# Two nucleus-pruned graph attention layers, then edge attention, over 3327 nodes

A Trainium2 kernel in raw Bass, and a series of changes to it. Each change is traced through the code, then its result is given.

The kernel runs as a sequence of phases: `phase_h`, `layer_step` for layer 0 and layer 1, `phase_mid` and `phase_edges`. Each phase is a block with one program per engine: `sp` and `pool` issue most DMAs, `pe` multiplies into PSUM banks, and `act` and `dve` evacuate the banks and compute on tiles of 128 nodes, 26 tiles in all. Inside a block only semaphores order the engines, and the engines meet at a barrier when a block ends. Semaphores made by `sem` are then reset by `pool` in `cleared`, while those in `kept_in` live through both layers. Layer 0 also prepares layer 1's queries and keys: `act` and `dve` put fp16 high and low parts into the two slots of `kq16`, and DMAs spread each tile to `qs1`, `kh1` and `kl1`, counted on `kq_spread` for tiles 0 to 23 and on `kq_last` for tiles 24 and 25.

## The inputs

The reference program's inputs, by name, type and shape:

~~~text
x: float32 [3327, 256]
adj: float32 [3327, 3327]
L0_gnn_W1: float32 [256, 64]
L0_gnn_W2: float32 [64, 64]
L0_gnn_W3: float32 [256, 64]
L0_gnn_U1: float32 [2, 256, 256]
L0_gnn_U2: float32 [2, 256, 256]
L0_gnn_U3: float32 [2, 256, 256]
L0_gnn_gamma: float32 [256]
L0_gnn_beta: float32 [256]
L1_gnn_weight: float32 [256, 256]
L1_gnn_bias: float32 [256]
L1_gnn_node_w: float32 [256, 1]
L1_gnn_edge_w: float32 [256, 256]
~~~

## The kernel

This version passes the check below. Parts that the changes do not touch are left out, as marked.

~~~python
from contextlib import ExitStack
import numpy as np
import concourse.bass as bass
from concourse import mybir
ALU = mybir.AluOpType
ACT = mybir.ActivationFunctionType
F32 = mybir.dt.float32
F16 = mybir.dt.float16
BF16 = mybir.dt.bfloat16
I8 = mybir.dt.int8
AX = mybir.AxisListType
P = 128
N = 3327
NT = -(-N // P)
NPAD = NT * P
D = 256
DA = 64
KC = D // P
HALF = NT // 2
CH = 512
NCH = -(-N // CH)
NPAIR = NT // 2
GRP = 4
NGRP = -(-NT // GRP)
EPS = 1e-5
P_NUC = 0.9
NEG_BIG = -9000000000000000.0
BISECT = 19
LOG_STEP = 8.0
LEAST = 0.9 * (1 - P_NUC) / N
HROW = D + 1 + NT
TRIPLES = -(-NT // 3)
BEATS = 2 * BISECT + 2
LAST = TRIPLES - 1
FIRST_PART = 10
APART = 14
HALVES = 8 * NT // LAST
MARGIN = 2.0 ** -19
PIECES = (0, 7, 14, 20, 26)
NPIECE = len(PIECES) - 1
class Own:
    def __init__(self, eng, sem):
        self.eng, self.sem, self.base, self.n = eng, sem, 0, 0
    def start(self, base):
        self.base, self.n = base, 0
# ... lines 46 to 49 left out
def chunk_width(c):
    return min(CH, N - c * CH)
def group_blocks(q):
    return range(GRP * q, min(GRP * q + GRP, NT))
def program(nc, x, adjT, adjR, W1T, W2, W3, U1, U2, U3, gamma, beta, weight, bias, edge_w, ident_in, out):
    with ExitStack() as ctx:
        def scratch(name, shape):
            return nc.dram_tensor(name, shape, F32, kind="Internal").ap()
# ... lines 58 to 63 left out
        psum = [ctx.enter_context(nc.psum_tensor(f"bank{b}", [P, CH], F32)) for b in range(8)]
        def sb_in(stack):
            return lambda name, shape, dt: stack.enter_context(nc.sbuf_tensor(name, shape, dt))
        def sem_in(stack):
            held = []
            def sem(name):
                held.append(stack.enter_context(nc.semaphore(name)))
                return held[-1]
            def cleared():
                with nc.Block() as block:
                    @block.gpsimd
                    def _(pool):
                        for s in held:
                            pool.sem_clear(s)
            return sem, cleared
        sb = sb_in(ctx)
        ident = sb("ident", [P, P], F32)
        rinv = sb("rinv", [P, NT], F32)
        cinv = sb("cinv", [P, NT], F32)
        csum = sb("csum", [P, NT], F32)
        with ExitStack() as l0:
            sb0 = sb_in(l0)
            later = [sb0(n, [P, NPAD], F16) for n in ("qs1", "kh1", "kl1")]
            kept_in = {n: l0.enter_context(nc.semaphore("s0_" + n)) for n in ("xt_stored", "su_stored", "zu_stored")}
            with ExitStack() as s0:
                sbs = sb_in(s0)
                qs, kh2, kl2 = (sbs(n, [P, NPAD], F16) for n in ("qs0", "kh0", "kl0"))
                wkq = sbs("wkq", [P, KC, P], F32)
                hb = sbs("hb", [P, NT, HROW], F32)
                phase_h(nc, sem_in, psum, sb_in, locals())
                layer_step(nc, sem_in, psum, sb_in, 0, (qs, kh2, kl2), hb, hb, locals())
            held = ctx.enter_context(ExitStack())
            def kept(name, shape):
                return held.enter_context(nc.sbuf_tensor(name, shape, F32, side="right"))
            xab = kept("xab", [P, NT, D])
            last_row = kept("last_row", [P, NPAD])
            last_wT = kept("last_wT", [P, 2, CH])
            last_xa = kept("last_xa", [P, 2, D])
            last_rk = kept("last_rk", [P, 6])
# ... lines 103 to 106 left out
        with ExitStack() as l1:
# ... lines 108 to 113 left out
            adj_in = [l1.enter_context(nc.semaphore(f"e_adj_in{i}")) for i in range(3)]
# ... lines 115 to 117 left out
def phase_h(nc, sem_in, psum, sb_in, env):
# ... lines 119 to 121 left out
    BATCH = (0, 2, 6, 10, 14, 18, 22, 26)
    NB = len(BATCH) - 1
    psW, psX, psK = psum[0], psum[1:4], psum[4:8]
    with ExitStack() as c:
# ... lines 126 to 129 left out
        q16 = sb("q16", [P, 4, P], F16)
        wq2 = sb("wq2", [P, KC, P], F32)
        wk2 = sb("wk2", [P, KC, P], F32)
        w1t = sb("w1t", [DA, D], F32)
        w2 = sb("w2", [DA, DA], F32)
        stat = sb("h_stat", [P, NT, 6], F32)
        mv = sb("h_mv", [P, NT, 2], F32)
        ve, inv, cor, nmr, power = (sb("h_" + n, [P, NT], F32) for n in ("ve", "inv", "cor", "nmr", "power"))
        x_in = [sem(f"h_x_in{i}") for i in range(NB)]
        S = {n: sem("h_" + n) for n in (
            "ident_in", "w12_in", "wk_in", "own_dve", "own_pool", "moments", "roots_ready", "consts", "h_ready", "w12_done", "w12_ready",
            "xt_done", "xt_ready", "qk_done", "k_high", "q_high", "qk_low", "q_kept")}
        c.callback(cleared)
        block = c.enter_context(nc.Block())
        @block.sync
        def _(sp):
            def load(i):
                tiles = slice(BATCH[i], BATCH[i + 1])
                sp.dma_start(xs[:, tiles, :], x[:, tiles, :]).then_inc(x_in[i], 16)
            load(0)
            load(1)
            sp.dma_start(ident[:], ident_in).then_inc(S["ident_in"], 16)
            sp.dma_start(w1t[:], W1T).then_inc(S["w12_in"], 16)
            sp.dma_start(w2[:], W2).then_inc(S["w12_in"], 16)
            for half in range(2):
                sp.dma_start(wk2[:, :, half * DA:(half + 1) * DA],
                             W3.rearrange("(c p) n -> p c n", p=P)).then_inc(S["wk_in"], 16)
            sp.dma_start(wkq[:, :, 0:DA], W3.rearrange("(c p) n -> p c n", p=P)).then_inc(S["wk_in"], 16)
            for i in range(2, NB):
                load(i)
        @block.gpsimd
        def _(pool):
            own = Own(pool, S["own_pool"])
            def inverse_roots(i):
                k = slice(BATCH[i], BATCH[i + 1])
                pool.wait_ge(S["moments"], BATCH[i + 1])
                r, v, w = inv[:, k], ve[:, k], cor[:, k]
                own.link(nc.gpsimd.tensor_scalar(v, mv[:, k, 1], EPS, None, ALU.add))
                own.link(nc.gpsimd.tensor_tensor(r, v, power[:, k], ALU.pow))
                for _ in range(2):
                    own.link(nc.gpsimd.tensor_tensor(w, r, r, ALU.mult))
                    own.link(nc.gpsimd.tensor_tensor(w, w, v, ALU.mult))
                    own.link(nc.gpsimd.tensor_scalar(w, w, -0.5, 1.5, ALU.mult, ALU.add))
                    own.link(nc.gpsimd.tensor_tensor(r, r, w, ALU.mult))
                own.link(nc.gpsimd.tensor_tensor(nmr[:, k], mv[:, k, 0], r, ALU.mult))
                nc.gpsimd.tensor_scalar(nmr[:, k], nmr[:, k], -1.0, None, ALU.mult).then_inc(S["roots_ready"], 1)
            def keep(t):
                pool.wait_ge(S["q_high"], t + 1)
                nc.gpsimd.tensor_copy(qs[0:DA, t * P:(t + 1) * P], q16[0:DA, t % 4, :]).then_inc(S["q_kept"], 1)
            own.link(nc.gpsimd.memset(power[:], -0.5))
            for i in range(NB + 2):
                if i < NB:
                    inverse_roots(i)
                if i >= 2:
                    for t in range(BATCH[i - 2], BATCH[i - 1]):
                        keep(t)
        @block.vector
        def _(dve):
            own = Own(dve, S["own_dve"])
            def statistics(i):
                dve.wait_ge(x_in[i], 16)
                for t in range(BATCH[i], BATCH[i + 1]):
                    own.link(nc.vector.bn_stats(stat[:, t], xs[:, t]))
                for t in range(BATCH[i], BATCH[i + 1]):
                    nc.vector.bn_aggr(mv[:, t], stat[:, t]).then_inc(S["moments"], 1)
            def low_parts(t):
                cols = slice(t * P, (t + 1) * P)
                dve.wait_ge(S["k_high"], t + 1)
                dve.wait_ge(S["q_high"], t + 1)
                nc.vector.tensor_tensor(kl2[:, cols], psK[t % 4][:, 0:P], kh2[:, cols], ALU.subtract)
                nc.vector.tensor_tensor(qs[DA:P, cols], psK[t % 4][DA:P, P:2 * P], q16[DA:P, t % 4, :], ALU.subtract).then_inc(S["qk_low"], 1)
            statistics(0)
            statistics(1)
            nc.vector.memset(hb[:, :, D:D + 1], 1.0).then_inc(S["consts"], 1)
            nc.vector.memset(hb[:, :, D + 1:HROW], 0.0).then_inc(S["consts"], 1)
            for i in range(NB):
                if i + 2 < NB:
                    statistics(i + 2)
                for t in range(BATCH[i], BATCH[i + 1]):
                    low_parts(t)
        @block.scalar
        def _(act):
            def positive(t):
                batch = next(i for i in range(NB) if BATCH[i + 1] > t)
                act.wait_ge(S["roots_ready"], batch + 1)
                nc.scalar.activation(hb[:, t, 0:D], xs[:, t], ACT.Relu, scale=inv[:, t:t + 1], bias=nmr[:, t:t + 1]).then_inc(S["h_ready"], 1)
            def columns(t):
                act.wait_ge(S["xt_done"], t + 1)
                if t >= 2:
                    act.wait_ge(S["qk_done"], t - 1)
                nc.scalar.activation(xT[:, t % 2], psX[t % 3][:, 0:D].rearrange("p (c n) -> p c n", c=KC), ACT.Copy).then_inc(S["xt_ready"], 1)
            def high_parts(t):
                act.wait_ge(S["qk_done"], t + 1)
                nc.scalar.activation(kh2[:, t * P:(t + 1) * P], psK[t % 4][:, 0:P], ACT.Copy).then_inc(S["k_high"], 1)
                if t >= 4:
                    act.wait_ge(S["qk_low"], t - 3)
                    act.wait_ge(S["q_kept"], t - 3)
                nc.scalar.activation(q16[:, t % 4, :], psK[t % 4][:, P:2 * P], ACT.Copy).then_inc(S["q_high"], 1)
            act.wait_ge(S["w12_done"], 1)
            for half in (wq2[:, :, 0:DA], wq2[:, :, DA:P], wkq[:, :, DA:P]):
                nc.scalar.activation(half, psW[:, 0:KC * DA].rearrange("p (c n) -> p c n", c=KC), ACT.Copy).then_inc(S["w12_ready"], 1)
            for t in range(NT + 3):
                if t < NT:
                    positive(t)
                if 1 <= t <= NT:
                    columns(t - 1)
                if t >= 3:
                    high_parts(t - 3)
        @block.tensor
        def _(pe):
            def turn(t):
                pe.wait_ge(S["h_ready"], t + 1)
                if t >= 3:
                    pe.wait_ge(S["xt_ready"], t - 2)
                for k in range(KC):
                    last = nc.tensor.transpose(psX[t % 3][:, k * P:(k + 1) * P], hb[:, t, k * P:(k + 1) * P], ident[:])
                last.then_inc(S["xt_done"], 1)
            def project(t):
                pe.wait_ge(S["xt_ready"], t + 1)
                if t >= 4:
                    pe.wait_ge(S["qk_low"], t - 3)
                for n, w in enumerate((wk2, wq2)):
                    for k in range(KC):
                        last = nc.tensor.matmul(psK[t % 4][:, n * P:(n + 1) * P], w[:, k, :], xT[:, t % 2, k, :], start=(k == 0), stop=(k == KC - 1))
                last.then_inc(S["qk_done"], 1)
            pe.wait_ge(S["w12_in"], 32)
            for k in range(KC):
                last = nc.tensor.matmul(psW[:, k * DA:(k + 1) * DA], w1t[:, k * P:(k + 1) * P], w2[:], start=True, stop=True)
            last.then_inc(S["w12_done"], 1)
            pe.wait_ge(S["ident_in"], 16)
            for t in range(NT + 2):
                if t < NT:
                    turn(t)
                if t == 2:
                    pe.wait_ge(S["wk_in"], 48)
                    pe.wait_ge(S["w12_ready"], 3)
                if t >= 2:
                    project(t - 2)
def due(b, start, stop, count):
    def before(x):
        return min(max(x - start, 0), stop - start) * count // (stop - start)
    return range(before(b), before(b + 1))
def roles(g):
    return [r for r in (0, 1, 2) if 3 * g + r < NT]
def load_order(g):
    return [r for r in ((1, 0) if g == LAST else (2, 0, 1)) if r in roles(g)]
def home(g, r):
    return 3 * (g % 2) + (2 - r if g == LAST else (r + g // 2) % 3)
def rate(it):
    if it + 1 < BISECT:
        up = 2.0 ** (LOG_STEP / 2 ** (it + 1))
        return up, 1.0 / up
    return 1.0 - MARGIN, 2.0 ** (-LOG_STEP / 2 ** it) * (1.0 - MARGIN)
def layer_step(nc, sem_in, psum, sb_in, s, qk, s_op, a_op, env):
# ... lines 284 to 287 left out
    SW = D * (s + 1)
    SN = SW + (1 - s)
    SX = NT if s == 0 else 0
    tag = f"s{s}_"
    NSLAB = 2 if s else 3
    RSX, RXA = (1, 2) if s else (6, 3)
    TURN, STRIDE = 21, 5
    psL, psT, psA, psS = psum[0:2], psum[2:4], psum[4:6], psum[6:8]
    LOADS = [(g, r) for g in range(TRIPLES) for r in load_order(g)]
    DONE = [(g, r) for g in range(TRIPLES) for r in roles(g)]
    USES = []
    ITEMS = ("turn", "su", "zu", "qk") if s == 0 else ()
# ... lines 300 to 305 left out
    PLACE = {use: v for v, use in enumerate(USES)}
    def sweeps(g, b):
        return [HALVES * g + h for h in due(b, 12 if s == 1 and g == 0 else 3, BEATS - 1, HALVES)] if g < LAST else []
    SWEPT = {}
# ... lines 310 to 318 left out
    with ExitStack() as c:
        sb = sb_in(c)
        sem, cleared = sem_in(c)
        rows = [env["last_row"] if s == 1 and h == home(LAST, 1) else sb(f"{tag}rows{h}", [P, NPAD], F32) for h in range(6)]
        dump = sb(tag + "dump", [P, NPAD], BF16)
        adump = sb(tag + "adump", [P, N], I8)
# ... lines 325 to 334 left out
        S = {n: sem(tag + n) for n in (
            "lg_done", "lg_free", "nb_ready", "exp_done", "w_ready", "rk_ready", "tr_done", "ev_done", "ax_done",
            "acc_free", "slab_used", "sa_free", "rows_zero", "a_eval", "a_begun", "a_over", "a_sgn", "a_fac", "a_mid",
            "weights")}
        if s == 0:
            strip = sb("strip", [P, 2, 7 * P], F32)
            strip_in = [sem(f"strip_in{i}") for i in range(2)]
            parts = sb("parts", [P, NT, 1 + NT], F32)
            u3 = sb("s0_u3", [P, KC, 2 * D], F32)
            xT = sb("s0_xT", [P, 2 * KC, P], F32)
            su_out = sb("s0_su_out", [P, 2 * D], F32)
            zu_out = sb("s0_zu_out", [P, 2 * D], F32)
            kq16 = sb("s0_kq16", [P, 2, 2, P], F16)
            S.update(env["kept_in"])
            wkq = env["wkq"]
            kq_spread = [sem(f"s0_kq_spread{i}") for i in range(2)]
            qs1, kh1, kl1 = env["later"]
            S.update({n: sem(tag + n) for n in (
                "col_done", "csum_done", "rsum_ready", "rinv_ready", "turned", "xt_ready", "su_done", "su_taken",
                "zu_done", "zu_taken", "qk_done", "kq_high", "kq_low", "kq_last")})
        else:
            xT = sb("s1_xT", [P, 2, D], F32)
            xt_in = [sem(f"s1_xt_in{i}") for i in range(2)]
            x2_in = [sem(f"s1_x2_in{i}") for i in range(NPIECE)]
            S.update({n: sem(tag + n) for n in (
                "xab_in", "c_own", "cinv_ready", "x2_ready", "xb_laid", "xb_added", "front_added", "back_added")})
            xa_added = [sem(f"{tag}xa_added{i}") for i in range(2)]
        slab_in = [sem(f"{tag}slab_in{i}") for i in range(NSLAB)]
        mass_done = [sem(f"{tag}mass{r}") for r in range(2)]
        begun, mid_ready, hit_ready = ([sem(f"{tag}{n}{r}") for r in range(2)] for n in ("begun", "mid", "hit"))
        def st(t, g, r):
            k = 3 * (g % 2) + r
            return t[:, k:k + 1]
        def row(g, r):
            return rows[home(g, r)][:, 0:N]
# ... lines 370 to 377 left out
        def spread_high(queue, t, done):
            cols = slice(t * P, (t + 1) * P)
            queue.wait_ge(S["kq_high"], t + 1)
            for to, rows_of in ((kh1[0:DA, cols], slice(0, DA)), (kh1[DA:P, cols], slice(0, DA)), (qs1[0:DA, cols], slice(DA, P))):
                queue.dma_start(to, kq16[rows_of, t % 2, 0, :]).then_inc(done, 16)
        def spread_low(queue, t, done):
            cols = slice(t * P, (t + 1) * P)
            queue.wait_ge(S["kq_low"], t + 1)
            for to, rows_of in ((kl1[0:DA, cols], slice(0, DA)), (kl1[DA:P, cols], slice(0, DA)), (qs1[DA:P, cols], slice(DA, P))):
                queue.dma_start(to, kq16[rows_of, t % 2, 1, :]).then_inc(done, 16)
# ... lines 388 to 390 left out
        def _(sp):
            def strips(i):
                t, p = divmod(i, NPIECE)
                n = PIECES[p + 1] - PIECES[p]
                if i >= NSLAB:
                    sp.wait_ge(S["slab_used"], i - NSLAB + 1)
                sp.dma_start(slab[:, i % NSLAB, 0:n, :], adjT[t, :, PIECES[p]:PIECES[p + 1], :]).then_inc(slab_in[i % NSLAB], 16)
                if s == 0:
                    if i >= 2:
                        sp.wait_ge(S["slab_used"], i - 1)
                    sp.dma_start(strip[:, i % 2, 0:n * P], adjR[t, :, PIECES[p] * P:PIECES[p + 1] * P]).then_inc(strip_in[i % 2], 16)
                elif p == 0:
                    if t >= 2:
                        sp.wait_ge(S["slab_used"], NPIECE * (t - 1))
                    sp.dma_start(xT[:, t % 2], sxT_d[t]).then_inc(xt_in[t % 2], 16)
            if s == 1:
                for n in ("xt_stored", "su_stored", "zu_stored"):
                    sp.wait_ge(env["kept_in"][n], 16 * NT)
                for p in range(NPIECE):
                    tiles = slice(PIECES[p], PIECES[p + 1])
                    sp.dma_start(s_op[:, tiles, :], su_d[tiles].rearrange("t p d -> p t d")).then_inc(x2_in[p], 16)
            for i in range(NSLAB):
                strips(i)
            sp.dma_start(u12[:, :, 0:D], w2d(U1[1 - s])).then_inc(S["weights"], 16)
            sp.dma_start(u12[:, :, D:2 * D], w2d(U2[1 - s])).then_inc(S["weights"], 16)
            if s == 0:
                for k in range(2):
                    sp.dma_start(u3[:, :, k * D:(k + 1) * D], w2d(U3[k])).then_inc(S["weights"], 16)
            else:
                sp.dma_start(a_op[:], zu_d[:, :, D:2 * D].rearrange("t p d -> p t d")).then_inc(S["xab_in"], 16)
            for i in range(NSLAB, NPIECE * NT):
                strips(i)
            if s == 0:
                for t in range(3 * LAST, NT):
                    spread_high(sp, t, S["kq_last"])
                    spread_low(sp, t, S["kq_last"])
                sp.wait_ge(S["kq_last"], 96 * len(roles(LAST)))
        @block.gpsimd
        def _(pool):
            def add_swept(t):
                pool.wait_ge(S["sa_free"], 2 * t + 2)
                pool.dma_start(zu_d[t, :, 0:D], sx_out[:, 0, 0:D], accum_op=ALU.add).then_inc(S["front_added"], 16)
                pool.wait_ge(S["front_added"], 16 * (t + 1))
                pool.dma_start(zu_d[t, :, 0:D], sx_out[:, 0, D:2 * D], accum_op=ALU.add).then_inc(S["back_added"], 16)
            def add_attended(f):
                pool.wait_ge(S["acc_free"], f + 1)
                pool.wait_ge(S["back_added"], 16 * (f + 1))
                pool.dma_start(zu_d[f, :, 0:D], xa_out[:, f % 2], accum_op=ALU.add).then_inc(xa_added[f % 2], 16)
            if s == 0:
                for t in range(3 * LAST):
                    spread_high(pool, t, kq_spread[t % 2])
                    spread_low(pool, t, kq_spread[t % 2])
                for i in range(2):
                    pool.wait_ge(kq_spread[i], 96 * (3 * LAST // 2))
            else:
                pool.dma_start(env["xb_d"], env["x"]).then_inc(S["xb_laid"], 16)
                pool.wait_ge(S["xb_laid"], 16)
                pool.dma_start(env["xb_d"], env["beta"].unsqueeze(1).to_broadcast([P, NT, D]), accum_op=ALU.add).then_inc(S["xb_added"], 16)
                pool.wait_ge(env["kept_in"]["zu_stored"], 16 * NT)
                for g in range(TRIPLES):
                    for b in range(2 * BISECT):
                        for n in attends_out(g, b):
                            add_attended(n)
                        for t in SWEPT.get((g, b), []):
                            add_swept(t)
                add_attended(3 * LAST)
                pool.wait_ge(S["back_added"], 16 * NT)
                pool.wait_ge(S["xb_added"], 16)
                for i in range(2):
                    pool.wait_ge(xa_added[i], 16 * (NT // 2 - i))
        @block.scalar
        def _(act):
# ... lines 463 to 467 left out
            def begin(g, r):
                act.wait_ge(S["exp_done"], LOADS.index((g, r)) + 1)
                nc.scalar.activation(st(target, g, 2), st(Z, g, r), ACT.Copy, scale=2.0 * P_NUC - 1.0).then_inc(S["a_begun"], 1)
                nc.scalar.activation(st(mid, g, 2), st(Z, g, r), ACT.Copy, scale=-LEAST * 2.0 ** LOG_STEP).then_inc(S["a_begun"], 1)
                act.wait_ge(S["a_begun"], 2 * (g + 1))
            def sides(g, it):
                up, down = rate(it)
                last = -1.0 if it + 1 == BISECT else 1.0
                nc.scalar.activation(fac[:], st(mid, g, 2), ACT.Copy, scale=last * (down - up) / 2).then_inc(S["a_fac"], 1)
                nc.scalar.activation(mean[:], st(mid, g, 2), ACT.Copy, scale=last * (down + up) / 2).then_inc(S["a_fac"], 1)
            def above(g, n):
                act.wait_ge(S["a_eval"], 2 * n + 1)
# ... lines 480 to 488 left out
            def evacuate(n):
                w = P * len(group_blocks(n % NGRP))
                act.wait_ge(S["tr_done"], n + 1)
                if n >= 2:
                    act.wait_ge(S["ax_done"], n - 1)
                nc.scalar.activation(wT[:, n % 2, 0:w], bank_of("quad", n)[:, 0:w], ACT.Copy).then_inc(S["ev_done"], 1)
            def attended(f):
                act.wait_ge(S["ax_done"], NGRP * (f + 1))
# ... lines 497 to 499 left out
                if s == 1 and f >= RXA:
                    act.wait_ge(xa_added[f % 2], 16 * (f // 2))
                nc.scalar.activation(xa_out[:, f % RXA], psA[f % 2][:, 0:D], ACT.Copy, scale=rk[:, f % 6:f % 6 + 1]).then_inc(S["acc_free"], 1)
            def swept(t):
                act.wait_ge(S["slab_used"], NPIECE * (t + 1))
# ... lines 505 to 509 left out
                if s == 0:
                    nc.scalar.activation(parts[:, t, :], psS[t % 2][:, D:SN + NT], ACT.Copy).then_inc(S["col_done"], 1)
                    nc.scalar.activation(sx_out[:, t % RSX], psS[t % 2][:, 0:SW], ACT.Copy).then_inc(S["sa_free"], 1)
                else:
                    act.wait_ge(S["cinv_ready"], 1)
# ... lines 515 to 517 left out
            def columns(t):
                act.wait_ge(S["turned"], t + 1)
                if t >= 1:
                    act.wait_ge(S["qk_done"], t)
                    act.wait_ge(S["xt_stored"], 16 * t)
                nc.scalar.activation(xT[:], bank_of("turn", t).rearrange("p (c n) -> p c n", n=P), ACT.Copy).then_inc(S["xt_ready"], 1)
            def send_columns(t):
                act.wait_ge(S["xt_ready"], t + 1)
                act.dma_start(sxT_d[t], flat(xT[:, 0:KC, :])).then_inc(S["xt_stored"], 16)
            def mixed(t):
                act.wait_ge(S["su_done"], t + 1)
                act.wait_ge(S["rinv_ready"], t // 3 + 1)
                if t >= 1:
                    act.wait_ge(S["su_stored"], 16 * t)
                nc.scalar.activation(su_out[:, 0:D], bank_of("su", t)[:, 0:D], ACT.Copy, scale=rinv[:, t:t + 1]).then_inc(S["su_taken"], 1)
                nc.scalar.activation(su_out[:, D:2 * D], bank_of("su", t)[:, D:2 * D], ACT.Copy).then_inc(S["su_taken"], 1)
            def send_mixed(t):
                act.wait_ge(S["su_taken"], 2 * (t + 1))
                act.dma_start(su_d[t], su_out[:]).then_inc(S["su_stored"], 16)
            def mixed_attended(t):
                act.wait_ge(S["zu_done"], t + 1)
                if t >= 1:
                    act.wait_ge(S["zu_stored"], 16 * t)
                nc.scalar.activation(zu_out[:], bank_of("zu", t)[:], ACT.Copy).then_inc(S["zu_taken"], 1)
            def send_attended(t):
                act.wait_ge(S["zu_taken"], t + 1)
                act.dma_start(zu_d[t], zu_out[:]).then_inc(S["zu_stored"], 16)
            def high_parts(t):
                act.wait_ge(S["qk_done"], t + 1)
                if t >= 2:
                    act.wait_ge(kq_spread[t % 2], 96 * (t // 2))
                nc.scalar.activation(kq16[:, t % 2, 0, :], bank_of("qk", t)[:, 0:P], ACT.Copy).then_inc(S["kq_high"], 1)
            def item(t, after):
                if after == 1:
# ... lines 552 to 614 left out
        def _(dve):
# ... lines 616 to 706 left out
            def low_parts(t):
                dve.wait_ge(S["kq_high"], t + 1)
                nc.vector.tensor_tensor(kq16[:, t % 2, 1, :], bank_of("qk", t)[:, 0:P], kq16[:, t % 2, 0, :], ALU.subtract).then_inc(S["kq_low"], 1)
            def column_rates():
                nc.vector.tensor_scalar(csum[:], csum[:], 1.0, None, ALU.add).then_inc(S["c_own"], 1)
# ... lines 712 to 722 left out
            if s == 1:
                for n in ("xt_stored", "su_stored", "zu_stored"):
                    dve.wait_ge(env["kept_in"][n], 16 * NT)
            for h in range(6):
                nc.vector.memset(rows[h][:, N:NPAD], 0.0).then_inc(S["rows_zero"], 1)
# ... lines 728 to 774 left out
            for e in range(2 * BISECT - FIRST_PART):
# ... lines 776 to 783 left out
                if s == 0 and e == 8:
                    row_sums(LAST - 1)
                    row_sums(LAST)
                if s == 0 and e == 9:
                    row_rates(LAST - 1)
                    row_rates(LAST)
                if e == BISECT - 1:
                    cut(LAST, 0)
                    scale(3 * LAST)
                    take_over()
                if s == 0 and e in (17, 19, 21):
                    low_parts(3 * (LAST - 1) + (e - 17) // 2)
                if s == 0 and e == 23:
                    nc.vector.tensor_reduce(csum[:], parts[:, :, 1:1 + NT].rearrange("p t j -> p j t"), AX.X, ALU.add).then_inc(S["csum_done"], 1)
                if s == 0 and e == 26:
                    low_parts(3 * LAST)
            cut(LAST, 1)
            scale(3 * LAST + 1)
            if s == 0:
                low_parts(3 * LAST + 1)
        @block.tensor
        def _(pe):
            def logits(n):
                l, ch = divmod(n, NCH)
                g, r = LOADS[l]
                t = 3 * g + r
                w = chunk_width(ch)
                if n >= 2:
                    pe.wait_ge(S["lg_free"], n - 1)
                cols = slice(ch * CH, ch * CH + w)
                lhs = qs[:, t * P:(t + 1) * P]
                nc.tensor.matmul(psL[n % 2][:, 0:w], lhs, kh2[:, cols], start=True, stop=False)
                nc.tensor.matmul(psL[n % 2][:, 0:w], lhs, kl2[:, cols], start=False, stop=True).then_inc(S["lg_done"], 1)
            def sweep(i, half):
                t, p = divmod(i, NPIECE)
                middle = (PIECES[p] + PIECES[p + 1]) // 2
                blocks = range(middle, PIECES[p + 1]) if half else range(PIECES[p], middle)
                acc = psS[t % 2][:, 0:SN]
                whole = psS[t % 2][:, 0:SN + SX]
                if s == 1 and t == 0:
                    pe.wait_ge(S["x2_ready"], p + 1)
                if p == 0 and half == 0:
                    if t >= 2:
                        pe.wait_ge(S["sa_free"], (s + 1) * (t - 1))
                    nc.tensor.matmul(whole, ident[:], s_op[:, t, 0:SN + SX], start=True, stop=False)
# ... lines 829 to 845 left out
            def claim(kind, i):
                v = PLACE[kind, i]
                if v >= 2:
# ... lines 849 to 855 left out
                    if old == "zu":
                        pe.wait_ge(S["zu_taken"], j + 1)
                    if old == "qk":
                        pe.wait_ge(S["kq_low"], j + 1)
                return psT[v % 2]
            def transposes(n):
# ... lines 862 to 897 left out
            def mix_attended(t):
                bank = claim("zu", t)
                nc.tensor.matmul(bank[:], xT[:, KC, :], u3[:, 0, :], start=True, stop=False)
                nc.tensor.matmul(bank[:, 0:D], ident[:], s_op[:, t, 0:D], start=False, stop=False, skip_group_check=True)
                nc.tensor.matmul(bank[:], xT[:, KC + 1, :], u3[:, 1, :], start=False, stop=True).then_inc(S["zu_done"], 1)
            def project(t):
                bank = claim("qk", t)
                for k in range(KC):
                    ins = nc.tensor.matmul(bank[:, 0:P], wkq[:, k, :], xT[:, KC + k, :], start=(k == 0), stop=(k == KC - 1))
                ins.then_inc(S["qk_done"], 1)
            pe.wait_ge(S["rows_zero"], 6)
            for n in range(3 * NCH):
# ... lines 910 to 946 left out
def flat(ap):
    return ap.rearrange("p a d -> p (a d)")
def phase_mid(nc, sem_in, psum, sb_in, env):
    ident, zu_d, xb_d, x1_d = env["ident"], env["zu_d"], env["xb_d"], env["x1_d"]
    hth, htl, sup, natt_in = (env[n] for n in ("hth", "htl", "sup", "natt_in"))
    BACK = 2
    LAG = 5
    RING = 10
    CELLS = 4
    psT, psE, psW = psum[0:2], psum[2:4], psum[4:8]
    PAIR = 2 * P
    xab, last_row, last_wT, last_xa, last_rk = (env[n] for n in ("xab", "last_row", "last_wT", "last_xa", "last_rk"))
    psL, psA = psum[2:4], psum[7]
    ROOTS_FIRST = 3
    def measured(i):
        return 2 * min(i + 1, NPAIR) + 2 * min(max(i + 1 - BACK, 0), NPAIR)
    with ExitStack() as c:
# ... lines 964 to 978 left out
        S = {n: sem("m_" + n) for n in (
# ... lines 980 to 985 left out
        def _(sp):
            def w2d(ap):
                return ap.rearrange("(c p) n -> p c n", p=P)
            def load(t):
                u = t % RING
                if t == NT - 1:
                    sp.wait_ge(S["last_added"], 16)
                sp.dma_start(tin[:, u, 0, :], zu_d[t, :, 0:D]).then_inc(t_in[u], 16)
                sp.dma_start(tin[:, u, 1, :], xb_d[:, t, :]).then_inc(t_in[u], 16)
            load(0)
            load(1)
            sp.dma_start(gam[:], env["gamma"]).then_inc(S["norm_in"], 16)
            for t in range(2, RING):
                load(t)
            sp.dma_start(ew[:], w2d(env["edge_w"])).then_inc(S["weights"], 16)
            sp.dma_start(wt[:], w2d(env["weight"])).then_inc(S["weights"], 16)
            for t in range(NT):
                sp.wait_ge(S["x1_ready"], t + 1)
                sp.dma_start(x1_d[:, t, :], x1[:, t % 6]).then_inc(x1_stored[t % 6], 16)
                if t + RING < NT:
                    load(t + RING)
                if t in (6, 10, 14):
                    k = (t - 6) // 4
                    sp.dma_start(env["adj"][:, k], env["adjR"][k]).then_inc(env["adj_in"][k], 16)
            for u in range(6):
                sp.wait_ge(x1_stored[u], 16 * len(range(u, NT, 6)))
        @block.gpsimd
        def _(pool):
            own = Own(pool, S["own_pool"])
            def inverse_roots(i):
                k = i % CELLS
                pool.wait_ge(S["moments"], measured(i))
                if i >= CELLS + BACK:
                    pool.wait_ge(S["h2_ready"], 2 * (i - CELLS - BACK + 1))
                if i >= CELLS:
                    pool.wait_ge(S["x1_ready"], 2 * (i - CELLS + 1))
                r, v, w = inv[:, k], ve[:, k], cor[:, k]
                own.link(nc.gpsimd.tensor_scalar(v, mv[:, k, :, 1], EPS, None, ALU.add))
                own.link(nc.gpsimd.tensor_tensor(r, v, power[:], ALU.pow))
                for _ in range(2):
                    own.link(nc.gpsimd.tensor_tensor(w, r, r, ALU.mult))
                    own.link(nc.gpsimd.tensor_tensor(w, w, v, ALU.mult))
                    own.link(nc.gpsimd.tensor_scalar(w, w, -0.5, 1.5, ALU.mult, ALU.add))
                    own.link(nc.gpsimd.tensor_tensor(r, r, w, ALU.mult))
                own.link(nc.gpsimd.tensor_tensor(nmr[:, k], mv[:, k, :, 0], r, ALU.mult))
                nc.gpsimd.tensor_scalar(nmr[:, k], nmr[:, k], -1.0, None, ALU.mult).then_inc(S["roots_ready"], 1)
            nc.gpsimd.memset(mv[:], 1.0).then_inc(S["cell_clear"], 1)
            own.link(nc.gpsimd.memset(power[:], -0.5))
            for i in range(NPAIR + BACK):
                if i == ROOTS_FIRST:
                    pool.wait_ge(S["last_scaled"], 1)
                    pool.dma_start(zu_d[NT - 1, :, 0:D], last_xa[:, 1], accum_op=ALU.add).then_inc(S["last_added"], 16)
                inverse_roots(i)
            pool.wait_ge(S["last_added"], 16)
        @block.vector
        def _(dve):
# ... lines 1042 to 1076 left out
            def low_parts(i):
# ... lines 1078 to 1081 left out
                for t in (2 * i, 2 * i + 1):
                    dve.wait_ge(S["node_high"], t + 1)
                    nc.vector.tensor_tensor(sup[:, t, D:2 * D], psW[t % 4][:, 0:D], sup[:, t, 0:D], ALU.subtract)
                    nc.vector.tensor_copy(natt_in[:, t:t + 1], psW[t % 4][:, D:D + 1]).then_inc(S["node_taken"], 1)
            dve.wait_ge(S["cell_clear"], 1)
            dve.wait_ge(S["norm_in"], 16)
# ... lines 1088 to 1095 left out
        def _(act):
            def positive(t):
                i, k = divmod(t, 2)
                cell = (i + BACK) % CELLS
                act.wait_ge(S["roots_ready"], i + BACK + 1)
                if t >= 4:
                    act.wait_ge(S["ht_done"], t - 3)
                nc.scalar.activation(h2[:, t % 4], x1[:, t % 6], ACT.Relu, scale=inv[:, cell, 2 + k:3 + k],
                                     bias=nmr[:, cell, 2 + k:3 + k]).then_inc(S["h2_ready"], 1)
            def columns(i):
                act.wait_ge(S["ht_done"], 2 * i + 2)
                if i >= 2:
                    act.wait_ge(S["node_done"], 2 * i - 2)
                nc.scalar.activation(hT[:, i % 2], psT[i % 2][:].rearrange("p (c n) -> p c n", c=KC), ACT.Copy).then_inc(S["ht_ready"], 1)
            def high_parts(i):
                cols = slice(2 * i * P, 2 * i * P + PAIR)
                act.wait_ge(S["edge_done"], i + 1)
                nc.scalar.activation(hth[:, :, cols], psE[i % 2][:].rearrange("p (c n) -> p c n", c=KC), ACT.Copy).then_inc(S["edge_high"], 1)
                for t in (2 * i, 2 * i + 1):
                    act.wait_ge(S["node_done"], t + 1)
                    nc.scalar.activation(sup[:, t, 0:D], psW[t % 4][:, 0:D], ACT.Copy).then_inc(S["node_high"], 1)
            for q in range(NGRP):
                w = P * len(group_blocks(q))
                act.wait_ge(S["last_turned"], q + 1)
                if q >= 2:
                    act.wait_ge(S["last_summed"], q - 1)
                nc.scalar.activation(last_wT[:, q % 2, 0:w], psL[q % 2][:, 0:w], ACT.Copy).then_inc(S["last_kept"], 1)
            act.wait_ge(S["last_summed"], NGRP)
            nc.scalar.activation(last_xa[:, 1], psA[:, 0:D], ACT.Copy, scale=last_rk[:, (NT - 1) % 6:(NT - 1) % 6 + 1]).then_inc(S["last_scaled"], 1)
            for i in range(2):
                for k in range(2):
                    positive(2 * i + k)
                if i == 0:
                    columns(0)
            for i in range(NPAIR):
                if i + 2 < NPAIR:
                    for k in range(2):
                        positive(2 * (i + 2) + k)
                if i + 1 < NPAIR:
                    columns(i + 1)
                high_parts(i)
# ... lines 1137 to 1188 left out
def own_chunk(t):
    return t // (CH // P)
KEPT = [(t, ch) for t in range(NT) for ch in range(own_chunk(t) + 1, NCH)]
MIRRORED = [(t, ch) for t in range(NT) for ch in range(own_chunk(t))]
def phase_edges(nc, sem_in, psum, sb_in, env):
# ... lines 1194 to 1197 left out
    AHEAD = 2
    EARLY = 2
    HALF = 4
    PEN = (0, 2 * CH, 4 * CH, N)
    STAGES = 4
    SLOTS = 6
    sc_d = env["sc_d"]
    with ExitStack() as c:
# ... lines 1206 to 1222 left out
        S = {n: sem("e_" + n) for n in (
# ... lines 1224 to 1231 left out
        def _(sp):
            for t in range(2):
                sp.dma_start(xr[:, t], x1_d[:, t, :]).then_inc(xr_in[t], 16)
            sp.dma_start(bias[:], env["bias"]).then_inc(S["bias_in"], 16)
            def put_aside(t, ch):
                i = KEPT.index((t, ch))
                blocks = range(ch * CH // P, min(NT, (ch + 1) * CH // P))
                cols = slice(t * P % CH, t * P % CH + P)
                sp.wait_ge(S["kept"], i + 1)
                sp.dma_start(sc_d[blocks[0]:blocks[-1] + 1, own_chunk(t), :, cols].rearrange("b p j -> p b j"),
                             stage[:, i % STAGES, 0:P * len(blocks)].rearrange("p (b j) -> p b j", j=P)).then_inc(put[i % STAGES], 16)
            def fetch(t, ch):
                m = MIRRORED.index((t, ch))
                for k in range(CH // P):
                    i = KEPT.index((ch * CH // P + k, own_chunk(t)))
                    sp.wait_ge(put[i % STAGES], 16 * (i // STAGES + 1))
                if m >= SLOTS:
                    t0, ch0 = MIRRORED[m - SLOTS]
                    sp.wait_ge(S["lg_done"], NCH * t0 + ch0 + 1)
                sp.dma_start(ring[:, m % SLOTS], sc_d[t, ch]).then_inc(ring_in[m % SLOTS], 16)
            for t in range(NT):
                for q in range(NCH):
                    if (t, q) in KEPT:
                        put_aside(t, q)
                    for ch in range(NCH):
                        if (t + 1, ch) in MIRRORED and min(ch + 2, NCH - 1) == q:
                            fetch(t + 1, ch)
        @block.gpsimd
        def _(pool):
            nc.gpsimd.affine_select(out=natt[:], in_=natt_in[:], pattern=[[-P, NT]], base=N - 1, channel_multiplier=-1,
                                    compare_op=ALU.is_ge, fill=-3e38).then_inc(na["cut"], 1)
            pool.wait_ge(na["top"], 1)
            nc.gpsimd.partition_all_reduce(col[:, 1:2], col[:, 0:1], P, bass.bass_isa.ReduceOp.max).then_inc(na["all_top"], 1)
            for t in range(NT):
                if t >= 1:
                    pool.wait_ge(adj_in[t % 3], 16 * (t // 3 + 1))
                    pool.wait_ge(S["exp_done"], t + 1)
                    nc.gpsimd.tensor_tensor(em[:, t % 3], em[:, t % 3], adj[:, t % 3], ALU.mult).then_inc(S["w_ready"], 1)
                if t == 0:
                    pool.wait_ge(na["exps"], 1)
                    nc.gpsimd.partition_all_reduce(col[:, 4:5], col[:, 3:4], P, bass.bass_isa.ReduceOp.add).then_inc(na["total"], 1)
                    pool.wait_ge(S["bias_in"], 16)
                pool.wait_ge(xr_in[t % 2], 16 * (t // 2 + 1))
                nc.gpsimd.tensor_tensor(xr[:, t % 2], xr[:, t % 2], bias[:], ALU.add).then_inc(S["xr_ready"], 1)
        @block.scalar
        def _(act):
# ... lines 1278 to 1286 left out
            def keep(t, ch):
# ... lines 1288 to 1290 left out
                if i >= STAGES:
                    act.wait_ge(put[i % STAGES], 16 * (i // STAGES))
                nc.scalar.activation(stage[:, i % STAGES, 0:w], psL[n % 2][:, 0:w], ACT.Copy).then_inc(S["kept"], 1)
            def next_rows(t):
                act.wait_ge(S["w_ready"], t - 2)
# ... lines 1296 to 1307 left out
            for t in range(NT):
                for q in range(NGRP):
# ... lines 1310 to 1312 left out
                    if n >= 4:
                        act.wait_ge(S["ax_done"], n - 3)
                    nc.scalar.activation(wh[:, n % 4, 0:w], psT[n % 4][:, 0:w], ACT.Copy).then_inc(S["hi_done"], 1)
                    if (t + AHEAD, q) in KEPT:
                        keep(t + AHEAD, q)
# ... lines 1318 to 1464 left out
_OUT = (P, NT, D)
def kernel(**inputs):
# ... lines 1467 to 1488 left out
    args = {k: nc.dram_tensor(k + "_dram", v.shape, mybir.dt.from_np(v.dtype), kind="ExternalInput").ap() for k, v in arrays.items()}
    out = nc.dram_tensor("out_dram", _OUT, F32, kind="ExternalOutput").ap()
# ... lines 1491 to 1495 left out
~~~

## The check

Each version is built for the chip and then run in the instruction-level simulator with its race detector on. The run must end, and the outputs must be finite and agree with the reference within bounds. A version can fail by a data race (a PSUM bank conflict among them), a semaphore race, a deadlock, NaN or inf, wrong values, a read of memory that it has not written, or a refusal by the build. The simulator fills memory that was never written with NaN and refuses most reads of bytes that still belong to an earlier tile.

## Change 1, to the kernel above

~~~diff
--- before.py
+++ after.py
@@ -84,7 +84,7 @@
         with ExitStack() as l0:
             sb0 = sb_in(l0)
             later = [sb0(n, [P, NPAD], F16) for n in ("qs1", "kh1", "kl1")]
-            kept_in = {n: l0.enter_context(nc.semaphore("s0_" + n)) for n in ("xt_stored", "su_stored", "zu_stored")}
+            kept_in = {n: l0.enter_context(nc.semaphore("s0_" + n)) for n in ("xt_stored", "su_stored", "zu_stored", "kq_spread0", "kq_spread1", "kq_last")}
             with ExitStack() as s0:
                 sbs = sb_in(s0)
                 qs, kh2, kl2 = (sbs(n, [P, NPAD], F16) for n in ("qs0", "kh0", "kl0"))
@@ -347,11 +347,11 @@
             kq16 = sb("s0_kq16", [P, 2, 2, P], F16)
             S.update(env["kept_in"])
             wkq = env["wkq"]
-            kq_spread = [sem(f"s0_kq_spread{i}") for i in range(2)]
+            kq_spread = [S["kq_spread0"], S["kq_spread1"]]
             qs1, kh1, kl1 = env["later"]
             S.update({n: sem(tag + n) for n in (
                 "col_done", "csum_done", "rsum_ready", "rinv_ready", "turned", "xt_ready", "su_done", "su_taken",
-                "zu_done", "zu_taken", "qk_done", "kq_high", "kq_low", "kq_last")})
+                "zu_done", "zu_taken", "qk_done", "kq_high", "kq_low")})
         else:
             xT = sb("s1_xT", [P, 2, D], F32)
             xt_in = [sem(f"s1_xt_in{i}") for i in range(2)]
@@ -440,8 +440,6 @@
                 for t in range(3 * LAST):
                     spread_high(pool, t, kq_spread[t % 2])
                     spread_low(pool, t, kq_spread[t % 2])
-                for i in range(2):
-                    pool.wait_ge(kq_spread[i], 96 * (3 * LAST // 2))
             else:
                 pool.dma_start(env["xb_d"], env["x"]).then_inc(S["xb_laid"], 16)
                 pool.wait_ge(S["xb_laid"], 16)
@@ -810,6 +808,10 @@
                 w = chunk_width(ch)
                 if n >= 2:
                     pe.wait_ge(S["lg_free"], n - 1)
+                if s == 1 and n == NCH - 1:
+                    for u in range(2):
+                        pe.wait_ge(env["kept_in"][f"kq_spread{u}"], 96 * (3 * LAST // 2))
+                    pe.wait_ge(env["kept_in"]["kq_last"], 96 * len(roles(LAST)))
                 cols = slice(ch * CH, ch * CH + w)
                 lhs = qs[:, t * P:(t + 1) * P]
                 nc.tensor.matmul(psL[n % 2][:, 0:w], lhs, kh2[:, cols], start=True, stop=False)
~~~

The change moves `kq_spread0`, `kq_spread1` and `kq_last` into `kept_in`, drops the closing `kq_spread` waits on `pool`, and adds waits for all three semaphores in `logits` of layer 1 at `n == NCH - 1`. Two things are to be checked: whether every `qs`, `kh2` and `kl2` column read by an earlier `logits` call has landed, and whether `kq16` outlives every spread that reads it.

`LOADS` opens with role 2 of triple 0, so the `logits` calls n = 0 to 5 read tile 2 of `qs` and columns 0 to 3071 of `kh2` and `kl2`, tiles 0 to 23. `pool` spread those in layer 0 with six DMAs of 16 per tile, twelve tiles per semaphore, 1152 on each. In `high_parts`, `act` waits for `96 * (t // 2)`, which is 1152 on `kq_spread[0]` at t = 24 and on `kq_spread[1]` at t = 25. Those are full totals, so the columns landed before layer 0's block ended. The new semaphores come from `l0`, outside `held`, so `cleared` leaves them and the waits of `pe` find 1152, 1152 and 192.

`kq16` is released when layer 0's stack closes. Apart from `low_parts` of `dve`, which runs inside the block, its readers are 144 DMAs of `pool` and twelve of `sp`. `spread_high(sp, 25, ...)` needs `kq_high` at 26, which `high_parts` raises after its own waits, so the 144 are finished. `sp` itself still waits for `kq_last` at 192. Every reader is done before the release.

Verdict: it passes the check.

Result: the version passed the check.

## Change 2, to the kernel above

~~~diff
--- before.py
+++ after.py
@@ -424,7 +424,6 @@
                 for t in range(3 * LAST, NT):
                     spread_high(sp, t, S["kq_last"])
                     spread_low(sp, t, S["kq_last"])
-                sp.wait_ge(S["kq_last"], 96 * len(roles(LAST)))
         @block.gpsimd
         def _(pool):
             def add_swept(t):
~~~

The change removes the wait on `kq_last` with which `sp` ends layer 0, after issuing the spreads of the last tiles. Two things are to be checked: whether all increments of `kq_last` arrive before `cleared` resets it, and whether the last spreads have finished with `kq16`, `qs1`, `kh1` and `kl1` before layer 1 reuses or reads those bytes.

`kq_last` is made by `sem(tag + n)`, so it is in `held` and `cleared` resets it. `sp` issues six DMAs for each of tiles 24 and 25, twelve increments of 16, 192 in all. The removed line kept `sp` inside the block until that total had arrived. Without it the program of `sp` ends once the DMAs are issued, and the barrier at the block's end sees only that. The Trainium skill, "DMA: Bandwidth & Descriptors", has the increments land after the data. The closing waits of `pool` are on `kq_spread`, for tiles 0 to 23. So `pool` can run `sem_clear` on `kq_last` while its increments are still to come.

The same DMAs read `kq16`, whose stack closes with layer 0, and write columns 3072 to 3327 of `qs1`, `kh1` and `kl1`, from which layer 1's `logits` takes the keys of chunk 6 and the queries of tiles 24 and 25. The wait on `kq_last` ordered these too, so this is a second fault. It lies behind the first: `cleared` runs at the end of layer 0's call, before layer 1 touches any of those bytes.

Verdict: it fails with a semaphore race.

Result: the version failed with a semaphore race.

~~~text
SemaphoreRace: Pool (I-12990) clears semaphore 165:s0_kq_last from 192 to 0 but is not ordered after these increments of it, which may then land after it:
  SP (I-1474) (incremented it to 16)
  SP (I-1475) (incremented it to 32)
  SP (I-1476) (incremented it to 48)
  SP (I-1478) (incremented it to 64)
  SP (I-1479) (incremented it to 80)
  SP (I-1480) (incremented it to 96)
  SP (I-1482) (incremented it to 112)
  SP (I-1483) (incremented it to 128)
~~~

## Change 3, to the kernel above

~~~diff
--- before.py
+++ after.py
@@ -440,8 +440,6 @@
                 for t in range(3 * LAST):
                     spread_high(pool, t, kq_spread[t % 2])
                     spread_low(pool, t, kq_spread[t % 2])
-                for i in range(2):
-                    pool.wait_ge(kq_spread[i], 96 * (3 * LAST // 2))
             else:
                 pool.dma_start(env["xb_d"], env["x"]).then_inc(S["xb_laid"], 16)
                 pool.wait_ge(S["xb_laid"], 16)
~~~

The change removes the two `kq_spread` waits with which `pool` ends its layer 0 work after issuing its spreads. Two things are to be checked: whether the `kq_spread` waits in `high_parts` cover every spread issued by `pool` before `cleared` resets those semaphores, and whether layer 1 is ordered after those spreads' reads of `kq16` and writes to `qs1`, `kh1` and `kl1`.

Each tile that `pool` spreads costs six DMAs of 16, three in `spread_high` and three in `spread_low`, 96 in all. Even tiles 0 to 22 count on `kq_spread[0]` and odd tiles 1 to 23 on `kq_spread[1]`, twelve tiles and 1152 each. `high_parts` makes `act` wait for `96 * (t // 2)`: 1152 on `kq_spread[0]` at t = 24 and 1152 on `kq_spread[1]` at t = 25. Both calls run, because `spread_high(sp, 25, ...)` needs `kq_high` at 26, one per `high_parts`. `act` thus takes both full totals inside the block, and the barrier at its end puts `cleared` after them.

The Trainium skill, "DMA: Bandwidth & Descriptors", states that the full count means all data has landed. So at 1152 on both semaphores every spread of `pool` has read `kq16` and written its columns of `qs1`, `kh1` and `kl1`. Tiles 24 and 25 go through `sp`, whose wait for `kq_last` at 96 × 2 = 192 is still there. Layer 1 begins behind the same barrier, after all of them.

Verdict: it passes the check.

Result: the version passed the check.
